# Order of the per-batch key/value summary and the attention combine in the Vector engine's step of the fused layers phase

A Trainium2 kernel in raw Bass, reviewed for correctness before it was run.

## The reference

~~~python
import numpy as np
import jax
import jax.numpy as jnp
def _softmax(x, axis=-1):
    return jax.nn.softmax(x, axis=axis)
def _gelu(x):
    return jax.nn.gelu(x, approximate=True)
def _silu(x):
    return jax.nn.silu(x)
def _sigmoid(x):
    return jax.nn.sigmoid(x)
def _layernorm(x, axis=-1, eps=1e-05):
    m = jnp.mean(x, axis=axis, keepdims=True)
    v = jnp.var(x, axis=axis, keepdims=True)
    return (x - m) / jnp.sqrt(v + eps)
def _scatter_add(tgt, idx, src, axis=0):
    return tgt.at[idx].add(src)
def _segment_sum(src, seg, n):
    return jax.ops.segment_sum(src, seg, n)
kernel_name = 'mk_seq_postln_d2_jaxref_r4_618889'
def setup_inputs(seed: int=0):
    np.random.seed(seed)
    _w = jnp.asarray
    def _L0_attn_setup():
        import jax, jax.numpy as jnp
        import numpy as np
        DIM = 256
        HEADS = 16
        DIM_HEAD = 64
        WS = 128
        LOOK_B = 1
        LOOK_F = 1
        SCALE = 8.0
        PAD_VALUE = -1
        NEG = -jnp.finfo(jnp.float32).max
        def l2norm(x):
            n = jnp.linalg.norm(x, axis=-1, keepdims=True)
            return x / jnp.maximum(n, 1e-12)
        def rotate_half(x):
            x1, x2 = jnp.split(x, 2, axis=-1)
            return jnp.concatenate([-x2, x1], axis=-1)
        def look_around(x, pad_value):
            pad_width = [(0, 0)] * x.ndim
            pad_width[1] = (LOOK_B, LOOK_F)
            xp = jnp.pad(x, pad_width, constant_values=pad_value)
            w = x.shape[1]
            return jnp.concatenate([xp[:, i:i + w] for i in range(LOOK_B + LOOK_F + 1)], axis=2)
        key = jax.random.key(seed)
        k1, k2, k3 = jax.random.split(key, 3)
        b, n = (2, 2048)
        return {'x': jax.random.normal(k1, (b, n, DIM), dtype=jnp.float32), 'w_qkv': jax.random.normal(k2, (DIM, 3 * HEADS * DIM_HEAD), dtype=jnp.float32) * DIM ** (-0.5), 'w_out': jax.random.normal(k3, (HEADS * DIM_HEAD, DIM), dtype=jnp.float32) * (HEADS * DIM_HEAD) ** (-0.5), 'q_scale': jnp.ones((DIM_HEAD,), dtype=jnp.float32), 'k_scale': jnp.ones((DIM_HEAD,), dtype=jnp.float32)}
    _L0_attn_in = _L0_attn_setup()
    def _L0_ffn_setup():
        import jax, jax.numpy as jnp
        import numpy as np
        EPS = 1e-05
        key = jax.random.key(seed)
        kx, kw, kb = jax.random.split(key, 3)
        B, S, K, N = (8, 2048, 256, 256)
        x = jax.random.normal(kx, (B, S, K), dtype=jnp.float32)
        W = jax.random.normal(kw, (N, K), dtype=jnp.float32) * 0.02
        weight_scale = jnp.maximum(jnp.max(jnp.abs(W), axis=1, keepdims=True) / 127.0, EPS)
        weight_int8 = jnp.clip(jnp.round(W / weight_scale), -128, 127).astype(jnp.int8)
        bias = jax.random.normal(kb, (N,), dtype=jnp.float32) * 0.01
        return {'x': x, 'weight_int8': weight_int8, 'weight_scale': weight_scale, 'bias': bias}
    _L0_ffn_in = _L0_ffn_setup()
    def _L1_attn_setup():
        import jax, jax.numpy as jnp
        import numpy as np
        B, S, IN_DIM = (8, 1024, 256)
        H, D = (16, 64)
        OUT_DIM = 256
        EPS = 1e-06
        HI = jax.lax.Precision.HIGHEST
        def _feature_map(t):
            return jax.nn.elu(t) + 1.0
        key = jax.random.key(seed)
        ks = jax.random.split(key, 9)
        sx = 1.0 / np.sqrt(IN_DIM)
        so = 1.0 / np.sqrt(H * D)
        return {'x': jax.random.normal(ks[0], (B, S, IN_DIM), jnp.float32), 'wq': jax.random.normal(ks[1], (IN_DIM, H, D), jnp.float32) * sx, 'bq': jnp.zeros((H, D), jnp.float32), 'wk': jax.random.normal(ks[2], (IN_DIM, H, D), jnp.float32) * sx, 'bk': jnp.zeros((H, D), jnp.float32), 'wv': jax.random.normal(ks[3], (IN_DIM, H, D), jnp.float32) * sx, 'bv': jnp.zeros((H, D), jnp.float32), 'wo': jax.random.normal(ks[4], (H, D, OUT_DIM), jnp.float32) * so, 'bo': jnp.zeros((OUT_DIM,), jnp.float32)}
    _L1_attn_in = _L1_attn_setup()
    def _L1_ffn_setup():
        import jax, jax.numpy as jnp
        import numpy as np
        def _bitlinear(x, w_latent):
            scale = jax.lax.stop_gradient(jnp.clip(jnp.mean(jnp.abs(w_latent), axis=1, keepdims=True), 1e-05, None))
            tern = jnp.clip(jnp.round(w_latent / scale), -1.0, 1.0)
            w = w_latent + jax.lax.stop_gradient(tern - w_latent)
            return x @ (w * scale).T
        key = jax.random.key(seed)
        ks = jax.random.split(key, 6)
        dim, hidden, rank = (256, 1024, 16)
        B, S = (4, 1024)
        x = jax.random.normal(ks[0], (B, S, dim), dtype=jnp.float32)
        w_fc = 0.02 * jax.random.normal(ks[1], (hidden, dim), dtype=jnp.float32)
        w_proj = 0.02 * jax.random.normal(ks[2], (dim, hidden), dtype=jnp.float32)
        u = 0.02 * jax.random.normal(ks[3], (hidden, rank), dtype=jnp.float32)
        v = 0.02 * jax.random.normal(ks[4], (rank, dim), dtype=jnp.float32)
        fast_b = jax.random.normal(ks[5], (rank, rank), dtype=jnp.float32)
        gate = jnp.float32(0.05)
        return {'x': x, 'fast_b': fast_b, 'w_fc': w_fc, 'w_proj': w_proj, 'u': u, 'v': v, 'gate': gate}
    _L1_ffn_in = _L1_ffn_setup()
    _d = {'L0_attn_x': _L0_attn_in['x'], 'L0_attn_w_qkv': _L0_attn_in['w_qkv'], 'L0_attn_w_out': _L0_attn_in['w_out'], 'L0_attn_q_scale': _L0_attn_in['q_scale'], 'L0_attn_k_scale': _L0_attn_in['k_scale'], 'L0_ffn_weight_int8': _L0_ffn_in['weight_int8'], 'L0_ffn_weight_scale': _L0_ffn_in['weight_scale'], 'L0_ffn_bias': _L0_ffn_in['bias'], 'L1_attn_wq': _L1_attn_in['wq'], 'L1_attn_bq': _L1_attn_in['bq'], 'L1_attn_wk': _L1_attn_in['wk'], 'L1_attn_bk': _L1_attn_in['bk'], 'L1_attn_wv': _L1_attn_in['wv'], 'L1_attn_bv': _L1_attn_in['bv'], 'L1_attn_wo': _L1_attn_in['wo'], 'L1_attn_bo': _L1_attn_in['bo'], 'L1_ffn_fast_b': _L1_ffn_in['fast_b'], 'L1_ffn_w_fc': _L1_ffn_in['w_fc'], 'L1_ffn_w_proj': _L1_ffn_in['w_proj'], 'L1_ffn_u': _L1_ffn_in['u'], 'L1_ffn_v': _L1_ffn_in['v'], 'L1_ffn_gate': _L1_ffn_in['gate']}
    _x0 = _d['L0_attn_x']
    _d['L0_attn_x'] = jax.random.normal(jax.random.fold_in(jax.random.key(seed), 1), (16, 512, 256), dtype=_x0.dtype)
    del _x0
    return _d
def reference(L0_attn_x, L0_attn_w_qkv, L0_attn_w_out, L0_attn_q_scale, L0_attn_k_scale, L0_ffn_weight_int8, L0_ffn_weight_scale, L0_ffn_bias, L1_attn_wq, L1_attn_bq, L1_attn_wk, L1_attn_bk, L1_attn_wv, L1_attn_bv, L1_attn_wo, L1_attn_bo, L1_ffn_fast_b, L1_ffn_w_fc, L1_ffn_w_proj, L1_ffn_u, L1_ffn_v, L1_ffn_gate):
    def _L0_attn_ref(x, w_qkv, w_out, q_scale, k_scale):
        import jax, jax.numpy as jnp
        import numpy as np
        DIM = 256
        HEADS = 16
        DIM_HEAD = 64
        WS = 128
        LOOK_B = 1
        LOOK_F = 1
        SCALE = 8.0
        PAD_VALUE = -1
        NEG = -jnp.finfo(jnp.float32).max
        def l2norm(x):
            n = jnp.linalg.norm(x, axis=-1, keepdims=True)
            return x / jnp.maximum(n, 1e-12)
        def rotate_half(x):
            x1, x2 = jnp.split(x, 2, axis=-1)
            return jnp.concatenate([-x2, x1], axis=-1)
        def look_around(x, pad_value):
            pad_width = [(0, 0)] * x.ndim
            pad_width[1] = (LOOK_B, LOOK_F)
            xp = jnp.pad(x, pad_width, constant_values=pad_value)
            w = x.shape[1]
            return jnp.concatenate([xp[:, i:i + w] for i in range(LOOK_B + LOOK_F + 1)], axis=2)
        b, n, _ = x.shape
        inner = HEADS * DIM_HEAD
        qkv = x @ w_qkv
        q, k, v = jnp.split(qkv, 3, axis=-1)
        def to_heads(t):
            return t.reshape(b, n, HEADS, DIM_HEAD).transpose(0, 2, 1, 3)
        q, k, v = map(to_heads, (q, k, v))
        q = l2norm(q) * q_scale
        k = l2norm(k) * k_scale
        B = b * HEADS
        q, k, v = (t.reshape(B, n, DIM_HEAD) for t in (q, k, v))
        w = n // WS
        bq = q.reshape(B, w, WS, DIM_HEAD) * SCALE
        bk = look_around(k.reshape(B, w, WS, DIM_HEAD), float(PAD_VALUE))
        bv = look_around(v.reshape(B, w, WS, DIM_HEAD), float(PAD_VALUE))
        seq3 = WS * (LOOK_B + 1 + LOOK_F)
        inv_freq = 1.0 / 10000.0 ** (jnp.arange(0, DIM_HEAD, 2, dtype=jnp.float32) / DIM_HEAD)
        t_pos = jnp.arange(seq3, dtype=jnp.float32)
        freqs = t_pos[:, None] * inv_freq[None, :]
        freqs = jnp.concatenate([freqs, freqs], axis=-1)
        qf = freqs[-WS:]
        bq = bq * jnp.cos(qf) + rotate_half(bq) * jnp.sin(qf)
        bk = bk * jnp.cos(freqs) + rotate_half(bk) * jnp.sin(freqs)
        seq = jnp.arange(n, dtype=jnp.int32)
        b_t = seq.reshape(1, w, WS)
        bk_t = look_around(b_t, PAD_VALUE)
        bq_t = b_t[..., :, None]
        bq_k = bk_t[..., None, :]
        pad_mask = bq_k == PAD_VALUE
        window_mask = (bq_k - WS * LOOK_F > bq_t) | (bq_t > bq_k + WS * LOOK_B) | pad_mask
        sim = jnp.einsum('bwid,bwjd->bwij', bq, bk)
        sim = jnp.where(window_mask, NEG, sim)
        attn = jax.nn.softmax(sim, axis=-1)
        out = jnp.einsum('bwij,bwjd->bwid', attn, bv)
        out = out.reshape(b, HEADS, n, DIM_HEAD).transpose(0, 2, 1, 3).reshape(b, n, inner)
        return out @ w_out
    def _L0_ffn_ref(x, weight_int8, weight_scale, bias):
        import jax, jax.numpy as jnp
        import numpy as np
        EPS = 1e-05
        B, S, K = x.shape
        x2 = x.reshape(-1, K)
        x_scale = jnp.maximum(jnp.abs(x2).max() / 127.0, EPS)
        x_int8 = jnp.clip(jnp.round(x2 / x_scale), -128, 127).astype(jnp.int8)
        acc_i32 = jax.lax.dot_general(x_int8, weight_int8.T, dimension_numbers=(((1,), (0,)), ((), ())), preferred_element_type=jnp.int32)
        out = acc_i32.astype(jnp.float32) * x_scale * weight_scale.T
        out = out + bias
        return out.reshape(B, S, -1)
    def _L1_attn_ref(x, wq, bq, wk, bk, wv, bv, wo, bo):
        import jax, jax.numpy as jnp
        import numpy as np
        B, S, IN_DIM = (8, 1024, 256)
        H, D = (16, 64)
        OUT_DIM = 256
        EPS = 1e-06
        HI = jax.lax.Precision.HIGHEST
        def _feature_map(t):
            return jax.nn.elu(t) + 1.0
        q = jnp.einsum('bsi,ihd->bshd', x, wq) + bq
        k = jnp.einsum('bsi,ihd->bshd', x, wk) + bk
        v = jnp.einsum('bsi,ihd->bshd', x, wv) + bv
        Q = _feature_map(q)
        K = _feature_map(k)
        KV = jnp.einsum('bshd,bshd->bhd', K, v, precision=HI)
        Ksum = jnp.sum(K, axis=1)
        Z = 1.0 / (Q * Ksum[:, None, :, :] + EPS)
        attn = Q * KV[:, None, :, :] * Z
        out = jnp.einsum('bshd,hdo->bso', attn, wo) + bo
        return jax.nn.gelu(out)
    def _L1_ffn_ref(x, fast_b, w_fc, w_proj, u, v, gate):
        import jax, jax.numpy as jnp
        import numpy as np
        def _bitlinear(x, w_latent):
            scale = jax.lax.stop_gradient(jnp.clip(jnp.mean(jnp.abs(w_latent), axis=1, keepdims=True), 1e-05, None))
            tern = jnp.clip(jnp.round(w_latent / scale), -1.0, 1.0)
            w = w_latent + jax.lax.stop_gradient(tern - w_latent)
            return x @ (w * scale).T
        h = _bitlinear(x, w_fc) + gate * (x @ v.T @ fast_b.T @ u.T)
        r = jnp.maximum(h, 0.0)
        return _bitlinear(r * r, w_proj)
    x = L0_attn_x
    x = _layernorm(x + _L0_attn_ref(x, L0_attn_w_qkv, L0_attn_w_out, L0_attn_q_scale, L0_attn_k_scale), axis=-1)
    x = _layernorm(x + _L0_ffn_ref(x, L0_ffn_weight_int8, L0_ffn_weight_scale, L0_ffn_bias), axis=-1)
    x = _layernorm(x + _L1_attn_ref(x, L1_attn_wq, L1_attn_bq, L1_attn_wk, L1_attn_bk, L1_attn_wv, L1_attn_bv, L1_attn_wo, L1_attn_bo), axis=-1)
    x = _layernorm(x + _L1_ffn_ref(x, L1_ffn_fast_b, L1_ffn_w_fc, L1_ffn_w_proj, L1_ffn_u, L1_ffn_v, L1_ffn_gate), axis=-1)
    return x
_drawn_inputs = setup_inputs
def setup_inputs(seed=0):
    import zlib
    import numpy as np
    out = dict(_drawn_inputs(seed))
    spreads = {'L0_attn_q_scale': (1.0, 0.589),
     'L0_attn_k_scale': (1.0, 0.584),
     'L1_attn_bq': (0.0, 2.0),
     'L1_attn_bk': (0.0, 2.0),
     'L1_attn_bv': (0.0, 0.1),
     'L1_attn_bo': (0.0, 0.1)}
    factors = {'L0_ffn_bias': 5.145,
     'L1_attn_wq': 35.928,
     'L1_ffn_fast_b': 8.0,
     'L1_ffn_u': 8.0,
     'L1_ffn_v': 8.0}
    for name, (base, spread) in spreads.items():
        noise = np.random.default_rng([zlib.crc32(name.encode()), seed]).standard_normal(out[name].shape)
        drawn = base * np.exp(spread * noise) if base else spread * noise
        out[name] = jnp.asarray(drawn.astype(out[name].dtype))
    for name, factor in factors.items():
        out[name] = (out[name] * factor).astype(out[name].dtype)
    return out
~~~

## The kernel before

This version failed with a data race:

~~~text
RaceCondition: Single-core race (core 0)
READ(b_nc) without proper synchronization with prior op WRITE(b_nc) which is DVE instruction #4973, but this READ is only synchronized with DVE instructions through #4972.
Prior Instruction I-16451 : DVE TensorScalarPtr wait:S[lay_kv_dve]>=7 out=[dt.float32@b_nc_set:[[8, 128], [1, 8]]] in=[dt.float32@b_cc_set:[[8, 128], [1, 8]], -1] op0=AluOpType.mult reverse0=False op1=AluOpType.bypass reverse1=False apply_transpose=False is_tensor_scalar_addr=False is_scalar_tensor_tensor=False is_tensor_tensor_scan=False negate_second_output=False  update:S[lay_kv_dve]++1
Current Instruction I-16454 : DVE TensorScalarPtr wait:S[lay_o_pe]>=6 out=[dt.float32@b_ring_set+512:[[8192, 128], [1, 512]]] in=[dt.float32@b_ring_set+1536:[[8192, 128], [1, 512]], dt.float32@b_nc_set+7:[[8, 128], [1, 1]], dt.float32@b_cc_set+7:[[8, 128], [1, 1]]] op0=AluOpType.mult reverse0=False op1=AluOpType.add reverse1=False apply_transpose=False is_tensor_scalar_addr=False is_scalar_tensor_tensor=False is_tensor_tensor_scan=False negate_second_output=False  update:S[lay_at_dve]++1
~~~

Parts that the change does not touch are left out, as marked.

~~~python
import itertools
import math
from contextlib import ExitStack
import numpy as np
import concourse.bass as bass
from concourse import mybir
from concourse.alu_op_type import AluOpType as ALU
F32 = mybir.dt.float32
F32R = mybir.dt.float32r
BF16 = mybir.dt.bfloat16
INT8, INT32 = (mybir.dt.int8, mybir.dt.int32)
ACT = mybir.ActivationFunctionType
AX = mybir.AxisListType
P = 128
B, S, DIM = (16, 512, 256)
TT = S // P
DC = DIM // P
HEADS, DH = (16, 64)
PAIRS = HEADS // 2
PW = 2 * DH
WS = 128
NW = S // WS
HD = HEADS * DH
HC = HD // P
HID = 1024
FC = HID // P
RANK = 16
Q_GAIN = 8.0
LN_EPS = 1e-05
NORM_FLOOR = 1e-12
SCALE_FLOOR = 1e-05
LIN_EPS = 1e-06
MASKED = 1e+30
INT_MAX, INT_MIN = (127.0, -128.0)
ROUND = 1.5 * 2.0 ** 23
GELU_C, GELU_A = (math.sqrt(2.0 / math.pi), 0.044715)
def semaphores(nc, prefix, *names):
    return {name: nc.alloc_semaphore(f"{prefix}_{name}") for name in names}
# ... lines 39 to 87 left out
def setup_attention(nc, io, mem):
    s = semaphores(nc, 'set1', 'load', 'late', 'hi_act', 'zero')
    arrived = [nc.alloc_semaphore(f'set1_wqkv{c}') for c in range(DC)]
# ... lines 91 to 141 left out
def run_attention(nc, io, mem, psum):
    SC, TP, PJ, QK = (psum['sc'], psum['tp'], psum['pj'], psum['qk'])
    TPS = (TP, SC[0][0])
# ... lines 145 to 607 left out
def attention_memory(nc, stack, amax):
    def sb(name, shape, dt=F32):
        return stack.enter_context(nc.sbuf_tensor('a_' + name, shape, dt))
# ... lines 611 to 626 left out
def attention_psum(nc, stack):
    def ps(name):
        return stack.enter_context(nc.psum_tensor(name, [P, 512], F32))
# ... lines 630 to 632 left out
def setup_layers(nc, io, mem, psum):
# ... lines 634 to 637 left out
    WQ = 3 * DC
    arrived = [nc.alloc_semaphore(f'set2_wqkv{k}') for k in range(WQ)]
    stages = [flat(t) for t in mem['y2'] + mem['y3'][0:2]]
    groups = [(io['w_fc'], FC, DIM), (io['w_proj'], DIM // P, HID)]
    EVACS = 4
# ... lines 643 to 796 left out
def run_layers(nc, io, mem, psum):
    K_BANK, V_BANK, Q_BANK = psum['a']
    O, D, T = (psum['o'], psum['d'], psum['t'])
# ... lines 800 to 807 left out
    FIRST, LAST = (-3, B + 2)
# ... lines 809 to 950 left out
    def act_round(e, s):
        e.wait_ge(g['qf_dve'], 2 * s + 2)
        if due(s):
            e.wait_ge(g['xi_pe'], s)
        e.activation(flat(mem['xi']), flat(mem['qf']), ACT.Identity,
            bias=mem['unround'][:, 0:1]).then_inc(g['xr_act'], 1)
    def act_round_transposed(e, s):
        e.wait_ge(g['xi_pe'], s + 1)
        if due(s):
            e.wait_ge(g['f0_pe'], 2 * s)
        e.activation(flat(mem['xi_t']), T16, ACT.Copy).then_inc(g['xi_act'], 1)
    def act_negative_exp(e, bank, buf, c, bias, part, out, event):
        e.activation(buf, bank[:, :], ACT.Relu, bias=mem[bias][:, c:c + 1], scale=-1.0).then_inc(g[part], 1)
        e.wait_ge(g[part], event + 1)
        e.activation(buf, buf, ACT.Exp, scale=-1.0).then_inc(g[out], 1)
    def act_k(e, s, c):
        e.wait_ge(g['k_pe'], HC * s + c + 1)
        act_negative_exp(e, K_BANK, mem['ek'], c, 'nbk', 'kr_act', 'ke_act', HC * s + c)
    def act_q(e, s, c):
        e.wait_ge(g['q_pe'], HC * s + c + 1)
        act_negative_exp(e, Q_BANK, mem['eq'], c, 'nbq', 'qr_act', 'qe_act', HC * s + c)
    def act_q_inverse(e, s, c):
        n = HC * s + c
        e.wait_ge(g['qu_dve'], n + 1)
        if due(n - 1):
            e.wait_ge(g['at_dve'], n - 1)
        z = mem['z'][c % 2]
        e.activation(z, mem['uq'][c % 2], ACT.Ln, bias=mem['eps'][:, 0:1],
            scale=mem['su'][:, s % 2, c:c + 1]).then_inc(g['ql_act'], 1)
        e.wait_ge(g['ql_act'], n + 1)
        e.activation(z, z, ACT.Exp, bias=mem['ln_eps'][:, 0:1], scale=-1.0).then_inc(g['qz_act'], 1)
    def act_relu(e, s, c):
        n = FC * s + c
        e.wait_ge(g['h_pe'], n + 1)
        if due(n - 1):
            e.wait_ge(g['sq_dve'], n - 1)
        e.activation(mem['r'][c % 2], V_BANK[:, :], ACT.Relu).then_inc(g['r_act'], 1)
    def act_square_high(e, s, c):
        n = FC * s + c
        e.wait_ge(g['sq_dve'], n + 1)
        if due(n - 1):
            e.wait_ge(g['d_pe'], n - 1)
        e.activation(mem['rhi'][c % 2][:, :], mem['sq'][c % 2], ACT.Copy).then_inc(g['rh_act'], 1)
    def act_gelu(e, s, k):
        e.wait_ge(g['o_dve'], 2 * s + k + 1)
        e.activation(mem['g1'][:, k, :], mem['gx'][:, k, :], ACT.Square).then_inc(g['gs_act'], 1)
    def act_gelu_gate(e, s, k):
        e.wait_ge(g['gc_dve'], 2 * (2 * s + k) + 2)
        t = mem['g2'][:, k, :]
        e.activation(t, t, ACT.Exp, scale=-2.0 * GELU_C).then_inc(g['gl_act'], 1)
        e.wait_ge(g['gl_act'], 2 * (2 * s + k) + 1)
        e.activation(t, t, ACT.Ln, bias=1.0).then_inc(g['gl_act'], 1)
        e.wait_ge(g['gl_act'], 2 * (2 * s + k) + 2)
        e.activation(t, t, ACT.Exp, scale=-1.0).then_inc(g['gz_act'], 1)
    def act_step(e, b, c):
        kv, at, square = (kv_unit(b, c), at_unit(b, c), square_unit(b, c))
        if inside(square[0]):
            act_square_high(e, *square)
        if c == 0 and inside(b - 2):
            act_high(e, 'y3_pe', 'y3h_act', mem['y3hi'], b - 2, 1)
        if c == 1 and inside(b + 2):
            act_round(e, b + 2)
        if c == 7 and inside(b - 1):
            n3.apply(e, b - 1, y3_rows(b - 1))
        if inside(kv[0]):
            act_k(e, *kv)
        if inside(at[0]):
            act_q_inverse(e, *at)
        if c == 0 and inside(b + 1):
            act_high(e, 'y2_pe', 'y2h_act', mem['y2hi'][(b + 1) % 2], b + 1, 0)
        if inside(b):
            act_q(e, b, c)
        if c == 0 and inside(b + 1):
            act_high(e, 'y2_pe', 'y2h_act', mem['y2hi'][(b + 1) % 2], b + 1, 1)
        if c == 2 and inside(b - 1):
            for k in range(2):
                act_gelu(e, b - 1, k)
        if c in (3, 4) and inside(b - 1):
            act_gelu_gate(e, b - 1, c - 3)
        if c == 5 and inside(b - 3):
            n4.apply(e, b - 3, y3_rows(b - 3))
        if c == 6 and inside(b + 2):
            n2.apply(e, b + 2, y2_rows(b + 2))
        if inside(b - 2):
            act_relu(e, b - 2, c)
        if c == 1 and inside(b + 2):
            act_round_transposed(e, b + 2)
        if c == 7 and inside(b - 1):
            act_high(e, 'y3_pe', 'y3h_act', mem['y3hi'], b - 1, 0)
    def dve_round(e, s):
        e.wait_ge(g['y_in'], 16 * (s + 1))
        if due(s):
            e.wait_ge(g['xr_act'], s)
        q, y = (flat(mem['qf']), flat(mem['y1']))
        e.tensor_scalar(q, y, xs[:, 1:2], INT_MIN, ALU.mult, ALU.max).then_inc(g['qf_dve'], 1)
        e.wait_ge(g['qf_dve'], 2 * s + 1)
        e.tensor_scalar(q, q, INT_MAX, ROUND, ALU.min, ALU.add).then_inc(g['qf_dve'], 1)
    def dve_int8_scale(e, s, k):
        e.wait_ge(g['f0_pe'], 2 * s + k + 1)
        if k == 0 and due(s - 3):
            e.wait_ge(g['y3_pool'], 2 * (s - 3))
        e.scalar_tensor_tensor(tile_pair(y2_rows(s), k), bank_rows(T), xs[:, 0:1], row_pair('ws'), ALU.mult,
            ALU.mult).then_inc(g['f0_dve'], 1)
    def dve_low(e, act, out, dst, hi, s, c):
        e.wait_ge(g[act], 2 * s + c + 1)
        e.tensor_tensor(dst[:, c, :], T[:, :], hi[:, c, :].bitcast(F32), ALU.subtract).then_inc(g[out], 1)
    def dve_k(e, s, c):
        e.wait_ge(g['ke_act'], HC * s + c + 1)
        e.scalar_tensor_tensor(mem['uk'][c % 2], K_BANK[:, :], mem['one_bk'][:, c:c + 1], mem['ek'], ALU.add,
            ALU.max,
            accum_out=mem['su'][:, s % 2, c:c + 1]).then_inc(g['ku_dve'], 1)
    def dve_v(e, s, c):
        e.wait_ge(g['ku_dve'], HC * s + c + 1)
        e.wait_ge(g['v_pe'], HC * s + c + 1)
        e.scalar_tensor_tensor(mem['uk'][c % 2], mem['uk'][c % 2], 1.0, V_BANK[:, :], ALU.mult, ALU.mult,
            accum_out=mem['kv'][:, c:c + 1]).then_inc(g['v_dve'], 1)
    def dve_sums(e, s):
        e.wait_ge(g['v_dve'], HC * s + HC)
        ks, kb, inv, cc = (mem['su'][:, s % 2, :], *(mem[k][:, :] for k in ('kb', 'ki', 'cc')))
        e.reciprocal(inv, ks)
        e.tensor_tensor(kb, ks, mem['bv'][:, :], ALU.mult).then_inc(g['kv_dve'], 1)
        e.wait_ge(g['kv_dve'], 4 * s + 1)
        e.tensor_tensor(kb, kb, mem['kv'][:, :], ALU.add).then_inc(g['kv_dve'], 1)
        e.wait_ge(g['kv_dve'], 4 * s + 2)
        e.tensor_tensor(cc, kb, inv, ALU.mult).then_inc(g['kv_dve'], 1)
        e.wait_ge(g['kv_dve'], 4 * s + 3)
        e.tensor_scalar(mem['nc'][:, :], cc, -1.0, None, ALU.mult).then_inc(g['kv_dve'], 1)
    def dve_at(e, s, c):
        n = HC * s + c
        e.wait_ge(g['qz_act'], n + 1)
        if c == 0:
            e.wait_ge(g['kv_dve'], 4 * s + 4)
        if due(n - 1):
            e.wait_ge(g['o_pe'], n - 1)
        e.tensor_scalar(mem['at'][c % 2], mem['z'][c % 2], mem['nc'][:, c:c + 1], mem['cc'][:, c:c + 1], ALU.mult,
            ALU.add).then_inc(g['at_dve'], 1)
    def dve_q(e, s, c):
        n = HC * s + c
        e.wait_ge(g['qe_act'], n + 1)
        e.tensor_scalar(mem['eq'], mem['eq'], -1.0, 1.0, ALU.add, ALU.add).then_inc(g['qt_dve'], 1)
        e.wait_ge(g['qt_dve'], n + 1)
        if due(n - 1):
            e.wait_ge(g['ql_act'], n - 1)
        e.scalar_tensor_tensor(mem['uq'][c % 2], Q_BANK[:, :], mem['one_bq'][:, c:c + 1], mem['eq'], ALU.add,
            ALU.max).then_inc(g['qu_dve'], 1)
    def dve_square(e, s, c):
        n = FC * s + c
        e.wait_ge(g['r_act'], n + 1)
        if due(n - 1):
            e.wait_ge(g['rl_pool'], n - 1)
        e.scalar_tensor_tensor(mem['sq'][c % 2], V_BANK[:, :], 0.0, mem['r'][c % 2], ALU.max,
            ALU.mult).then_inc(g['sq_dve'], 1)
    def dve_out_bias(e, s, k):
        e.wait_ge(g['o_pe'], HC * s + HC)
        if k == 0 and due(s):
            e.wait_ge(g['gm_dve'], 2 * s)
        e.tensor_tensor(bank_rows(mem['gx'][:, k, :]), bank_rows(O[k]), row_pair('bo'),
            ALU.add).then_inc(g['o_dve'], 1)
    def dve_gelu_inner(e, s, k):
        e.wait_ge(g['gb_pool'], 2 * s + k + 1)
        t = mem['g2'][:, k, :]
        e.tensor_tensor(t, mem['g1'][:, k, :], mem['gx'][:, k, :], ALU.mult).then_inc(g['gc_dve'], 1)
        e.wait_ge(g['gc_dve'], 2 * (2 * s + k) + 1)
        e.tensor_scalar(t, t, -25.0, None, ALU.max).then_inc(g['gc_dve'], 1)
    def dve_gelu(e, s, k):
        e.wait_ge(g['gz_act'], 2 * s + k + 1)
        e.tensor_tensor(mem['g1'][:, k, :], mem['g2'][:, k, :], mem['gx'][:, k, :], ALU.mult).then_inc(g['gm_dve'],
            1)
    def dve_down(e, s, k):
        e.wait_ge(g['d_pe'], FC * s + FC)
        if k == 0 and due(s):
            e.wait_ge(g['y4_pool'], 2 * s)
        e.tensor_tensor(bank_rows(mem['dn'][:, k, :]), bank_rows(D[k]), row_pair('psc'),
            ALU.mult).then_inc(g['p_dve'], 1)
    def dve_stats(e, norm, added, s, rows):
        e.wait_ge(g[added], 2 * s + 2)
        norm.stats(e, s, rows)
    def dve_step(e, b, c):
        kv, at = (kv_unit(b, c), at_unit(b, c))
        if c == 0 and inside(b - 2):
            dve_low(e, 'y3h_act', 'y3l_dve', mem['y3lo'], mem['y3hi'], b - 2, 1)
        if c == 1 and inside(b - 3):
            for k in range(2):
                dve_down(e, b - 3, k)
        if c == 2 and inside(b - 1):
            for k in range(2):
                dve_out_bias(e, b - 1, k)
        if c in (3, 4) and inside(b + 2):
            dve_int8_scale(e, b + 2, c - 3)
        if c == 4 and inside(b - 3):
            dve_stats(e, n4, 'y4_pool', b - 3, y3_rows(b - 3))
        if c == 5 and inside(b - 1):
            dve_gelu(e, b - 1, 1)
        if c == 6 and inside(b - 1):
            dve_stats(e, n3, 'y3_pool', b - 1, y3_rows(b - 1))
        if c == 7 and inside(b + 3):
            dve_round(e, b + 3)
        if inside(kv[0]):
            dve_k(e, *kv)
            dve_v(e, *kv)
        if c == 0 and inside(b):
            dve_sums(e, b)
        if inside(at[0]):
            dve_at(e, *at)
        if c == 0 and inside(b + 1):
            dve_low(e, 'y2h_act', 'y2l_dve', mem['y2lo'][(b + 1) % 2], mem['y2hi'][(b + 1) % 2], b + 1, 0)
        if inside(b):
            dve_q(e, b, c)
        if c == 0 and inside(b + 1):
            dve_low(e, 'y2h_act', 'y2l_dve', mem['y2lo'][(b + 1) % 2], mem['y2hi'][(b + 1) % 2], b + 1, 1)
        if c == 3 and inside(b - 1):
            for k in range(2):
                dve_gelu_inner(e, b - 1, k)
        if c == 4 and inside(b - 1):
            dve_gelu(e, b - 1, 0)
        if c == 5 and inside(b + 2):
            dve_stats(e, n2, 's2_pool', b + 2, y2_rows(b + 2))
        if inside(b - 2):
            dve_square(e, b - 2, c)
        if c == 7 and inside(b - 1):
            dve_low(e, 'y3h_act', 'y3l_dve', mem['y3lo'], mem['y3hi'], b - 1, 0)
    def pool_bias(e, s):
        e.wait_ge(g['y_in'], 16 * (s + 1))
        e.wait_ge(g['qf_dve'], 2 * s + 1)
        e.tensor_tensor(mem['y1'][:, :, :], mem['y1'][:, :, :],
            mem['bias'][:, :].unsqueeze(1).to_broadcast([P, TT, DIM]), ALU.add).then_inc(g['yb_pool'], 1)
    def pool_int8_sum(e, s, k):
        e.wait_ge(g['f0_dve'], 2 * s + k + 1)
        e.wait_ge(g['yb_pool'], s + 1)
        rows = halves(y2_rows(s), k)
        e.tensor_tensor(rows, rows, halves(mem['y1'], k), ALU.add).then_inc(g['s2_pool'], 1)
    def pool_gelu_inner(e, s, k):
        e.wait_ge(g['gs_act'], 2 * s + k + 1)
        e.tensor_scalar(mem['g1'][:, k, :], mem['g1'][:, k, :], GELU_A, 1.0, ALU.mult,
            ALU.add).then_inc(g['gb_pool'], 1)
    def pool_gelu_sum(e, s, k):
        e.wait_ge(g['gm_dve'], 2 * s + k + 1)
        if k == 0 and due(s - 2):
            e.wait_ge(g['y_out'], 16 * (s - 2))
        e.tensor_tensor(halves(y3_rows(s), k), mem['g1'][:, k, :], halves(y2_rows(s), k),
            ALU.add).then_inc(g['y3_pool'], 1)
    def pool_down_sum(e, s, k):
        e.wait_ge(g['p_dve'], 2 * s + k + 1)
        rows = halves(y3_rows(s), k)
        e.tensor_tensor(rows, rows, mem['dn'][:, k, :], ALU.add).then_inc(g['y4_pool'], 1)
    def pool_square_low(e, s, c):
        n = FC * s + c
        e.wait_ge(g['rh_act'], n + 1)
        if due(n - 1):
            e.wait_ge(g['d_pe'], n - 1)
        e.tensor_tensor(mem['rlo'][c % 2][:, :], mem['sq'][c % 2], mem['rhi'][c % 2][:, :].bitcast(F32),
            ALU.subtract).then_inc(g['rl_pool'], 1)
    def pool_step(e, b, c):
        square = square_unit(b, c)
        if inside(square[0]):
            pool_square_low(e, *square)
        if c == 0 and inside(b + 2):
            pool_bias(e, b + 2)
        if c == 1 and inside(b - 3):
            for k in range(2):
                pool_down_sum(e, b - 3, k)
        if c == 2 and inside(b - 1):
            for k in range(2):
                pool_gelu_inner(e, b - 1, k)
        if c in (3, 4) and inside(b + 2):
            pool_int8_sum(e, b + 2, c - 3)
        if c == 4 and inside(b - 3):
            n4.rstd(e, b - 3)
        if c == 5 and inside(b - 1):
            for k in range(2):
                pool_gelu_sum(e, b - 1, k)
        if c == 5 and inside(b + 2):
            n2.rstd(e, b + 2)
        if c == 6 and inside(b - 1):
            n3.rstd(e, b - 1)
    def all_steps(e, step):
        for b in range(FIRST, LAST + 1):
            for c in range(HC):
                step(e, b, c)
    y1 = io['y1'].rearrange('(b t p) d -> b p t d', t=TT, p=P)
    out = io['out'].rearrange('(b t p) d -> b p t d', t=TT, p=P)
    with nc.Block() as block:
        @block.sync
        def _(e):
            for b in range(FIRST, LAST + 1):
                if inside(b + 3):
                    if due(b + 3):
                        e.wait_ge(g['s2_pool'], 2 * (b + 3))
                    e.dma_start(mem['y1'][:, :, :], y1[b + 4]).then_inc(g['y_in'], 16)
                if inside(b - 3):
                    e.wait_ge(n4.sems['y_act'], b - 2)
                    e.dma_start(out[b - 3], y3_rows(b - 3)[:, :, :]).then_inc(g['y_out'], 16)
            e.wait_ge(g['y_in'], 16 * B)
            e.wait_ge(g['y_out'], 16 * B)
        @block.gpsimd
        def _(e):
            all_steps(e, pool_step)
        @block.scalar
        def _(e):
            all_steps(e, act_step)
        @block.vector
        def _(e):
            all_steps(e, dve_step)
        @block.tensor
        def _(e):
            all_steps(e, pe_step)
def layers_memory(nc, stack, amax):
    def sb(name, shape, dt=F32):
        return stack.enter_context(nc.sbuf_tensor('b_' + name, shape, dt))
    mem = {k: sb(k, v) for k, v in dict(wo=[P, HC, DIM], ident=[P, P], ring=[P, 16, S], y1=[P, TT, DIM], qf=[P, TT,
        DIM], ws=[P, DIM], bo=[P, DIM], bias=[P, DIM], psc=[P, DIM], g1=[P, 2, S], g2=[P, 2, S], dn=[P, 2, S],
        half=[P, TT], eps=[P, 1], ln_eps=[P, 1], unround=[P, 1], xs=[P, 2], top=[P, 2], gate=[P, 1], wst=[P, 4, FC],
        nbq=[P, HC], nbk=[P, HC], bq=[P, HC], bk=[P, HC], one_bq=[P, HC], one_bk=[P, HC], bv=[P, HC],
        su=[P, 2, HC], kv=[P, HC], kb=[P, HC], ki=[P, HC], cc=[P, HC], nc=[P, HC], **Norm.buffers('ln2'),
        **Norm.buffers('ln3'), **Norm.buffers('ln4')).items()}
    mem['whi'], mem['wlo'] = (sb(k, [P, 3, DC, HD], F32R) for k in ('whi', 'wlo'))
    mem['fhi'], mem['flo'] = (sb(k, [P, DC, HID], F32R) for k in ('fhi', 'flo'))
    mem['proj_t'] = sb('proj_t', [P, FC, DIM], F32R)
    for k, n in dict(y2=4, y3=3).items():
        mem[k] = [sb(f'{k}_{i}', [P, TT, DIM]) for i in range(n)]
    for k in ('y2hi', 'y2lo'):
        mem[k] = [sb(f'{k}{i}', [P, DC, S], F32R) for i in range(2)]
    mem['y3hi'], mem['y3lo'] = (sb(k, [P, DC, S], F32R) for k in ('y3hi', 'y3lo'))
    for k in ('rhi', 'rlo'):
        mem[k] = [sb(f'{k}{i}', [P, S], F32R) for i in range(2)]
    mem['w8raw'] = sb('w8raw', [P, DC, DIM // 4], INT32)
    mem['w8'], mem['ident16'] = (sb('w8', [P, DC, DIM], BF16), sb('ident16', [P, P], BF16))
    mem['xi'], mem['xi_t'] = (sb('xi', [P, TT, DIM], BF16), sb('xi_t', [P, DC, S], BF16))
    ring = mem['ring']
    for i, k in enumerate(('at', 'z', 'r', 'sq', 'uq')):
        mem[k] = [ring[:, 2 * i + j, :] for j in range(2)]
    mem['uk'] = [ring[:, i, :] for i in (10, 11)]
    mem['ek'], mem['eq'] = (ring[:, i, :] for i in (12, 13))
    mem['gx'] = ring[:, 14:16, :]
    rows = flat(ring)
    for i, k in enumerate(('w_rows', 'w_less', 'w_tern')):
        mem[k] = rows[:, 4 * S * i:4 * S * (i + 1)]
    mem['fc_t'] = rows[:, 12 * S:16 * S].rearrange('p (c n) -> p c n', c=DC)
    mem['bu'], mem['u_t'] = (flat(mem['g1'])[0:RANK, :], flat(mem['g2'])[0:RANK, :])
    mem['v'], mem['fb'] = (mem['qf'][0:RANK, 0, :], mem['qf'][0:RANK, 1, 0:RANK])
    mem['ones'], mem['diag'] = (mem['dn'][:, 0, 0:P], mem['dn'][:, 1, 0:DIM])
    mem['amax'] = amax
    return mem
def layers_psum(nc, stack):
    def ps(name):
        return stack.enter_context(nc.psum_tensor(name, [P, 512], F32))
    return {'a': [ps(k) for k in ('k', 'v_up', 'q')], 'o': [ps('out0'), ps('out1')],
        'd': [ps('down0'), ps('down1')], 't': ps('t')}
def build(nc, io):
    with ExitStack() as both:
        amax = both.enter_context(nc.sbuf_tensor('amax', [P, TT * B], F32))
        with ExitStack() as stack:
            mem, psum = (attention_memory(nc, stack, amax), attention_psum(nc, stack))
            setup_attention(nc, io, mem)
            run_attention(nc, io, mem, psum)
        with ExitStack() as stack:
            mem, psum = (layers_memory(nc, stack, amax), layers_psum(nc, stack))
            setup_layers(nc, io, mem, psum)
            run_layers(nc, io, mem, psum)
def pair_columns(w):
    w = w.reshape(DC, P, 3, PAIRS, PW).transpose(1, 0, 3, 2, 4)
    return np.ascontiguousarray(w.reshape(P, DC, 3 * HD))
def rotary_tables():
    inv_freq = (1.0 / 10000.0 ** (np.arange(0, DH, 2, dtype=np.float32) / DH)).astype(np.float32)
    n = np.arange(S)[:, None]
    sign = np.where(np.arange(DH) < DH // 2, -1.0, 1.0)
    out = []
    for shift in (WS, 0):
        angle = np.concatenate([(n + shift) * inv_freq.astype(np.float64)] * 2, axis=1)
        out += [np.cos(angle), np.sin(angle) * sign]
    return np.stack(out, axis=1).astype(np.float32)
def chunk_columns(w):
    w = np.stack(w).reshape(3, DC, P, HD)
    return np.ascontiguousarray(w.transpose(2, 0, 1, 3).reshape(P, 3 * DC, HD))
def chunk_bias(v):
    return np.ascontiguousarray(v.reshape(HC, P).T)
def kernel(**inputs):
    import concourse.bacc as bacc
    from concourse.bass_utils import run_bass_kernel_spmd
    a = {k: np.asarray(v) for k, v in inputs.items()}
    arrays = {'x': a['L0_attn_x'].reshape(B * S, DIM), 'wqkv0': pair_columns(a['L0_attn_w_qkv']),
        'wo0': a['L0_attn_w_out'], 'q_scale': a['L0_attn_q_scale'], 'k_scale': a['L0_attn_k_scale'],
        'trig': rotary_tables(), 'ident': np.eye(P, dtype=np.float32),
        'w8': np.ascontiguousarray(a['L0_ffn_weight_int8'].T).view(np.int32),
        'ws': a['L0_ffn_weight_scale'].reshape(DIM), 'bias': a['L0_ffn_bias'],
        'wqkv1': chunk_columns([a['L1_attn_wq'], a['L1_attn_wk'], a['L1_attn_wv']]),
        'bq': chunk_bias(a['L1_attn_bq']), 'bk': chunk_bias(a['L1_attn_bk']), 'bv': chunk_bias(a['L1_attn_bv']),
        'wo1': a['L1_attn_wo'].reshape(HD, DIM), 'bo': a['L1_attn_bo'], 'fast_b': a['L1_ffn_fast_b'],
        'w_fc': a['L1_ffn_w_fc'], 'w_proj': a['L1_ffn_w_proj'], 'u_t': np.ascontiguousarray(a['L1_ffn_u'].T),
        'v': a['L1_ffn_v'], 'gate': a['L1_ffn_gate'].reshape(1, 1)}
    nc = bacc.Bacc('TRN2', target_bir_lowering=False, num_devices=1)
    io = {k: nc.dram_tensor(k, v.shape, mybir.dt.from_np(v.dtype), kind='ExternalInput').ap() for k,
        v in arrays.items()}
    io['y1'] = nc.dram_tensor('y1', ((B + 1) * S, DIM), F32, kind='Internal').ap()
    io['out'] = nc.dram_tensor('out', (B * S, DIM), F32, kind='ExternalOutput').ap()
    build(nc, io)
    result = run_bass_kernel_spmd(nc, [arrays], core_ids=[0])
    return result.results[0]['out'].reshape(B, S, DIM)
~~~

## The change

The layers phase runs as a software pipeline in which the Vector engine combines each attention chunk one step after that chunk's query work. The last chunk of a batch is therefore combined in the first step of the next batch, the same step that computes the next batch's coefficients. The change issues the combine ahead of that computation, so the chunk uses its own batch's `cc` and `nc`. The single pair of coefficient buffers is kept.

~~~diff
--- before.py
+++ after.py
@@ -1147,12 +1147,12 @@
             dve_round(e, b + 3)
         if inside(kv[0]):
             dve_k(e, *kv)
             dve_v(e, *kv)
+        if inside(at[0]):
+            dve_at(e, *at)
         if c == 0 and inside(b):
             dve_sums(e, b)
-        if inside(at[0]):
-            dve_at(e, *at)
         if c == 0 and inside(b + 1):
             dve_low(e, 'y2h_act', 'y2l_dve', mem['y2lo'][(b + 1) % 2], mem['y2hi'][(b + 1) % 2], b + 1, 0)
         if inside(b):
             dve_q(e, b, c)
~~~

## The check

The check is the build for the chip, then a run in the instruction-level simulator with its race detector on. The run must end, and the outputs must be finite and agree with the reference within bounds. The ways it can end:

A. it passes
B. a data race: two accesses to the same memory (SBUF, PSUM or DRAM) that nothing orders, a PSUM bank conflict among them
C. a semaphore race: a wait that different increments can meet, or an increment or clear that is not ordered with a wait and can change what the wait sees
D. deadlock or hang: instructions wait on each other for ever, whether the build finds the cycle, the simulator stops, or the run times out
E. NaN or inf turns up in an output or on the way
F. wrong values: finite, but they differ from the reference by more than the check allows
G. a read of memory that was never written or still holds another tile's data, or an access out of bounds
H. the build refuses the kernel: no space, an operand or instruction that the hardware rules do not allow, or a check of the builder such as low-precision accumulation
I. the chip stops the program with an error

## The review, before the run

**What the earlier message fixes.** The prior write waits `lay_kv_dve>=7`, which is `4*s+3` with s=1, so it is the `nc` write of `dve_sums(1)`. The read waits `o_pe>=6`, which is `n-1` with n=7, so it is `dve_at(0,7)`. Hence `at_unit(1,0)` is (0,7). The old order overwrote `cc` and `nc` with batch 1 before batch 0's last chunk read them. That was a missing wait and also wrong data.

**RAW on `nc`/`cc` after the change.** `dve_at(b-1,7)` now precedes `dve_sums(b)`. Its values come from `dve_sums(b-1)`. `dve_at(b-1,0)` waited for these with `e.wait_ge(g['kv_dve'], 4 * s + 4)`, and chunks 1 to 7 follow on the same engine. Safe.

**WAR on `nc`/`cc`.** `dve_sums(b)` writes `cc` only after `kv_dve >= 4s+2`, and `nc` only after `4s+3`. Those increments come from DVE instructions issued after the moved `dve_at`, so the read has completed. No other reader of batch b-1's coefficients remains. Safe.

**Deadlock.** The moved call waits for `qz_act` of (b-1,7) and for `o_pe >= n-1`.
- The ACT side needs only `qu_dve` of (b-1,7), from step (b-1,7), and an older `at_dve`.
- Nothing in that chain needs `kv_dve` of batch b.
- `dve_sums` then waits only on DVE semaphores.
- For c other than 0 the order is unchanged. At b=0 the at unit is outside. At b=B only `dve_at` is emitted.

**`su` and `kv`.** `su` has two slots by `s % 2`. `dve_k(b+1,0)` reuses the slot of b-1 in step (b,1). It waits on `ke_act` of an ACT instruction issued after `act_q_inverse(b-1,7)`. `kv` column 0 is rewritten in step (b,1), after `dve_sums(b)` has read it and passed its waits.

**Code the earlier run had not reached (from b=1, c=1 onward).**
- `gx`: `dve_out_bias` waits `gm_dve >= 2s`, and that follows the ACT square through `gz_act`.
- `g1`: `act_gelu(s)` has no direct wait on the Pool read of s-1. ACT already ran `n3.apply(s-1)`, which should depend on Pool's `n3.rstd`, issued after `pool_gelu_sum`. Safe if `apply` waits on `rstd`; `n2` uses the same class and had already run.
- `y3hi`/`y3lo`: the c==7 `act_high` follows `act_relu(b-2,7)`, which waits for the last `h_pe`. `dve_low` follows it through `y3h_act`.
- `r`, `sq`, `rhi`, `rlo`: two slots each, with reuse gated by `sq_dve`, `rl_pool` and `d_pe` at `n-1`.
- `dn`: gated by `y4_pool >= 2s`.
- `y2` with four slots waits `y3_pool >= 2(s-3)`. `y3` with three slots waits `y_out >= 16(s-2)`. Both counts match the last user.
- `gl_act` rises by two per half and `gc_dve` by two per half, and the waits agree.

**Numerics.** `at = cc - cc*z` with `z = eps/(Q*Ksum+eps)` equals the reference quotient. Q=0 gives z near 1 and a result near 0. The clamp at -25 keeps the exponent near 40, which is finite in fp32. Chunk 7 now uses the right batch.

**Least trusted.** The unseen `pe_step` must hold `O`, `D`, `T` and the shared `V_BANK` correctly once the MLP is live. In particular, out(b,0) must not start before `dve_out_bias(b-1)` in step (b,2). PE must also not block there ahead of the q and up matmuls that DVE needs in step (b,1). A second, smaller doubt is `y_out`: two output DMAs can be in flight on that one semaphore.

Chances: A 78%, B 9%, C 3%, D 3%, E 1%, F 4%, G 1%, H 0.5%, I 0.5%.

Forecast: A

## The result

The version failed with a semaphore race.

~~~text
SemaphoreRace: SP (I-12048) increments semaphore 213:lay_y_out from 16 to 32 and is not ordered after Pool (I-12311)'s wait for it >= 16, which can be met by SP (I-12044) (incremented it to 16) and also by this update: on hardware the wait may pass after either.
~~~

## The repair

A later version passed the same check. Against the failing version:

~~~diff
--- before.py
+++ after.py
@@ -1233,18 +1233,20 @@
         @block.sync
         def _(e):
             for b in range(FIRST, LAST + 1):
                 if inside(b + 3):
                     if due(b + 3):
                         e.wait_ge(g['s2_pool'], 2 * (b + 3))
                     e.dma_start(mem['y1'][:, :, :], y1[b + 4]).then_inc(g['y_in'], 16)
                 if inside(b - 3):
                     e.wait_ge(n4.sems['y_act'], b - 2)
+                    if due(b - 3):
+                        e.wait_ge(g['y_out'], 16 * (b - 3))
                     e.dma_start(out[b - 3], y3_rows(b - 3)[:, :, :]).then_inc(g['y_out'], 16)
             e.wait_ge(g['y_in'], 16 * B)
             e.wait_ge(g['y_out'], 16 * B)
         @block.gpsimd
         def _(e):
             all_steps(e, pool_step)
         @block.scalar
         def _(e):
             all_steps(e, act_step)
~~~

## Why

**The fault.** The store loop on SP issues each output DMA without waiting for the one before:

`e.wait_ge(n4.sems['y_act'], b - 2)`
`e.dma_start(out[b - 3], y3_rows(b - 3)[:, :, :]).then_inc(g['y_out'], 16)`

Pool uses the same semaphore to learn that an old `y3` buffer has been stored, in `pool_gelu_sum`: `e.wait_ge(g['y_out'], 16 * (s - 2))`.

**Counting the message out.**
- Every store adds 16 and nothing else shown increments `y_out`. The update to 16 is therefore the store of `out[0]`, at b=3. The update from 16 to 32 is the store of `out[1]`, at b=4.
- Pool's wait for 16 has `16 * (s - 2)` equal to 16, so s=3. `pool_step` calls it at c=5 with `b - 1` = 3, so also at b=4.
- The store of `out[1]` needs `y_act >= 2`. That comes from `n4.apply` for batch 1, which ACT issues at step (4,5). Pool's part of that norm, `n4.rstd(e, b - 3)`, stands at step (4,4), before Pool's wait at (4,5). SP's other wait at b=4, `s2_pool` for 14 ahead of the load, is met by `pool_int8_sum` for batch 6, which also ends at step (4,4).
- So nothing that releases the second store comes after Pool's wait, and nothing makes the second store wait for the first to finish.

Both DMAs may then be in flight. A count of 16 may be made of increments from both, so it does not prove that the store of batch 0 has finished. That is what "can be met by SP (I-12044) ... and also by this update" says.

**Why it appeared now.** These lines are the same before and after the change. The previous version stopped on `b_nc`, which the values place at step (1,0), before the first store. Moving `dve_at` ahead of `dve_sums` cured that race. It has nothing to do with `y_out`; it only let the run get as far as the stores.

**The repair.** Two added lines do all the work:

`if due(b - 3):`
`e.wait_ge(g['y_out'], 16 * (b - 3))`

At b=4 SP waits for 16 before it issues the store of `out[1]`. In general, store j starts only when stores 0 to j-1 have all completed. A count of 16·j can then come only from those j stores.

The second store's update is still not ordered after Pool's wait. It no longer needs to be, because the count is already a full 16 before that update can begin. This removes the hazard and does not merely silence the check. The added wait cannot block for ever: it is only for SP's own DMAs already issued. The shown diff is the whole difference, and that version passed.

**A contrast in the same loop.** `y_in` also has one semaphore for many DMAs, but each load after the first waits `g['s2_pool'], 2 * (b + 3)`. That count is reached only after the previous load has been consumed, so two loads never overlap.

**Not settled.** The definitions of `due`, `y3_rows` and `Norm` are in lines left out; the three `y3` buffers and the wait values fit reuse by `s % 3`. No run shows whether the two stores overlap in time or whether values were harmed.

## On a chip

The fault could do harm on a chip. The Trainium skill's page "DMA: Bandwidth & Descriptors" says that when two DMAs in flight share a semaphore, early engine completions of the later one can fill the count before the earlier has finished; Pool could then overwrite `y3` rows that the first store has yet to read, giving wrong rows in `out`. The stores are issued one batch apart, so whether they would really overlap is not shown.

## The review in hindsight

The review found the cause and chose another letter. It wrote: "A second, smaller doubt is `y_out`: two output DMAs can be in flight on that one semaphore." That is the fault, yet C received 3% and the forecast was A.

The step that stopped short came earlier: "`y3` with three slots waits `y_out >= 16(s-2)`. Both counts match the last user." The target was checked against the number of stores that should have finished. That is true, but whether a count of 16 can come only from store 0 was left as a doubt and not worked out.

Placing the two sides in code order would have settled it. The store of `out[1]` and Pool's wait for 16 both belong to b=4. The store's own guard is `n4.sems['y_act']`, and SP's wait on `s2_pool` comes before it; the Pool part of both precedes Pool's wait, and SP has no `y_out` wait until after the loop. The `y_in` load a few lines above carries exactly the kind of guard that the store lacks.

The analysis of the moved `dve_at` was right, and the earlier race did not return.

## What to carry to other kernels

For each semaphore that a stream of DMAs increments, check that the next DMA cannot be issued until the earlier ones have completed, or until every wait on the smaller count has passed. A right target number is not enough, since increments of 16 from two DMAs in flight can mix. When a change cures an early failure, go through the parts of the pipeline that the stopped run never reached, the output stores at its end among them.
